# A change to a kernel

A Trainium2 kernel in raw Bass. Each change is traced through the code before it is run; then its result is given, and at the end why.

## The inputs

From the reference program:

~~~python
kernel_name = 'mk_adj_preln_d2_adj_r2_ce2e62'
_drawn_inputs = setup_inputs
def setup_inputs(seed: int=0):
    np.random.seed(seed)
    _w = jnp.asarray
    def _rec_inputs():
        import jax
        import jax.numpy as jnp
        _gk = jax.random.key(seed)
        x = -0.0005207 + 1.001 * jax.random.normal(jax.random.fold_in(_gk, 1), (4096, 128), jnp.float32)
        _w = (1.0 + jnp.arange(4096, dtype=jnp.float32)) ** (-0.5)
        _w = _w / _w.mean()
        _pij = jnp.clip(0.00195312 * _w[:, None] * _w[None, :], 0.0, 1.0)
        _a = jax.random.uniform(jax.random.fold_in(_gk, 2), (4096, 4096)) < _pij
        _a = jnp.logical_or(_a, jnp.eye(4096, dtype=bool))
        _af = _a.astype(jnp.float32)
        _af = _af * jax.random.uniform(jax.random.fold_in(_gk, 3), (4096, 4096), jnp.float32, 0.05, 1)
        adj = _af
        return (x, adj)
    x, adj = _rec_inputs()
    def _L0_gnn_setup():
        import jax, jax.numpy as jnp
        import numpy as np
        N = 8192
        IN_DIM = 128
        OUT_DIM = 128
        def _message(X, A, W):
            deg = jnp.sum(A, axis=1, keepdims=True)
            A_norm = A / jnp.where(deg > 0, deg, 1.0)
            return A_norm @ X @ W
        key = jax.random.key(seed)
        k1, k2, k3, k4 = jax.random.split(key, 4)
        X = jax.random.normal(k1, (N, IN_DIM), dtype=jnp.float32)
        A = jax.random.uniform(k2, (N, N), dtype=jnp.float32)
        W_in = jax.random.normal(k3, (IN_DIM, OUT_DIM), dtype=jnp.float32) / np.sqrt(IN_DIM)
        W_out = jax.random.normal(k4, (IN_DIM, OUT_DIM), dtype=jnp.float32) / np.sqrt(IN_DIM)
        return {'X': X, 'A': A, 'W_in': W_in, 'W_out': W_out}
    _L0_gnn_all = _L0_gnn_setup()
    _L0_gnn_in = {k: v for k, v in _L0_gnn_all.items() if k in ('W_in', 'W_out')}
    del _L0_gnn_all
    def _L1_gnn_setup():
        import jax, jax.numpy as jnp
        import numpy as np
        N = 8192
        U = 128
        AVG_DEGREE = 32
        key = jax.random.key(seed)
        kx, ka, kw = jax.random.split(key, 3)
        x = jax.random.normal(kx, (N, U), dtype=jnp.float32)
        adj = (jax.random.uniform(ka, (N, N)) < AVG_DEGREE / N).astype(jnp.float32)
        W = jax.random.normal(kw, (U, U), dtype=jnp.float32) * 0.05
        b = jnp.zeros((U,), dtype=jnp.float32)
        return {'x': x, 'adj': adj, 'W': W, 'b': b}
    _L1_gnn_all = _L1_gnn_setup()
    _L1_gnn_in = {k: v for k, v in _L1_gnn_all.items() if k in ('W', 'b')}
    del _L1_gnn_all
    return {'x': x, 'adj': adj, 'L0_gnn_W_in': _L0_gnn_in['W_in'], 'L0_gnn_W_out': _L0_gnn_in['W_out'], 'L1_gnn_W': _L1_gnn_in['W'], 'L1_gnn_b': _L1_gnn_in['b']}
def setup_inputs(seed=0):
    import zlib
    import numpy as np
    out = dict(_drawn_inputs(seed))
    spreads = {'L1_gnn_b': (0.0, 0.1)}
    factors = {}
    for name, (base, spread) in spreads.items():
        noise = np.random.default_rng([zlib.crc32(name.encode()), seed]).standard_normal(out[name].shape)
        drawn = base * np.exp(spread * noise) if base else spread * noise
        out[name] = jnp.asarray(drawn.astype(out[name].dtype))
    for name, factor in factors.items():
        out[name] = (out[name] * factor).astype(out[name].dtype)
    return out
~~~

## The kernel

This version passes the check below. Parts that the changes do not touch are left out, as marked.

~~~python
from contextlib import ExitStack
import concourse.bass as bass
from concourse import mybir
F32, F32R = mybir.dt.float32, mybir.dt.float32r
ACT = mybir.ActivationFunctionType
ALU = mybir.AluOpType
AX = mybir.AxisListType
N = 4096
D = 128
P = 128
NQ, R = 4, 32
SPAN = 1024
HALF = 512
ITERS = N // SPAN
NCX = SPAN // P
C = N // P
STRIPS = HALF // R
QCOLS = SPAN // NQ
PIECES = 2 * C // NCX
UPP = 4
UNITS = PIECES * UPP
PASS_UNITS = ITERS * UNITS
SLOTS = 4
TDEPTH = 4
SLOT_OF = (0, 2, 3, 1)
LEAD = 2
DVE_NORMS = (0, 4)
WHOLE = UNITS // 2
LOAD = 16 * NQ
EPS = 1e-5
def blocks_after(u):
    return (u - 1,) * (u > 0) + (u,) * (u == UNITS - 1)
def gnn_kernel(nc, x, adj, w_in, w_out, w_sage, bias, out):
    ctx = ExitStack()
    with ctx:
        def sb(name, shape, dt=F32):
            return ctx.enter_context(nc.sbuf_tensor(name, shape, dt))
        def bank(name):
            return ctx.enter_context(nc.psum_tensor(name, [P, HALF], F32))
        def sem(name):
            return ctx.enter_context(nc.semaphore(name))
        raw = sb("raw", [P, SLOTS, STRIPS * QCOLS])
        turned = sb("turned", [P, TDEPTH, 2, HALF])
        high = sb("high", [P, 4, HALF], F32R)
        low = sb("low", [P, 4, HALF], F32R)
        h_full = sb("h_full", [P, C, D])
        h_high = sb("h_high", [P, C, D], F32R)
        h_low = sb("h_low", [P, C, D], F32R)
        y_full = sb("y_full", [P, C // 2, D])
        y_high = sb("y_high", [P, C // 2, D], F32R)
        y_low = sb("y_low", [P, C // 2, D], F32R)
        x2 = sb("x2", [P, C, D])
# ... lines 53 to 78 left out
        half_sum = [bank("half_sum0"), bank("half_sum1")]
# ... lines 80 to 90 left out
        slot_in = [sem(f"slot_in{i}") for i in range(SLOTS)]
        unit_turned = sem("unit_turned")
# ... lines 93 to 95 left out
        unit_used = sem("unit_used")
        natural_used = sem("natural_used")
# ... lines 98 to 101 left out
        project_read = sem("project_read")
# ... lines 103 to 108 left out
        x_added = sem("x_added")
        x_scaled = sem("x_scaled")
# ... lines 111 to 113 left out
        y_ready = sem("y_ready")
        swish_ready = sem("swish_ready")
        sum_ready = sem("sum_ready")
        stored = sem("stored")
        block = ctx.enter_context(nc.Block())
        def turned_slot(unit):
            return unit % TDEPTH
        def natural_block(b):
            return raw[:, 2 * (b // 4 % 2) + 1, SPAN * (b % 4):SPAN * (b % 4 + 1)]
        def split_free(ps, unit):
            return unit - 1 if ps == 0 else unit - 3
        def splits(ps, v, u):
            before = ps * PASS_UNITS + v * UNITS + u
            return before if ps == 0 or (ps == 1 and isinstance(v, int) and v == 0 and u < WHOLE) else before - WHOLE
        def splits_of_kind(ps, v, u):
            before = ps * (PASS_UNITS // 2) + v * (UNITS // 2) + u // 2
            return before if ps == 0 else before - WHOLE // 2
        def whole_unit(ps, v, u):
            return ps == 1 and isinstance(v, int) and v == 0 and u < WHOLE
        def wait_unless_none(eng, sem_, value):
            if not isinstance(value, int) or value > 0:
                eng.wait_ge(sem_, value)
        def load_x_spans(eng, at, spans):
            for k in spans:
                for q in range(NQ):
                    r0 = SPAN * k + QCOLS * q
                    eng.dma_start(x_rows[at][R * q:R * (q + 1), NCX * k:NCX * (k + 1), :],
                                  x[r0:r0 + QCOLS, :].rearrange("(c r) d -> r c d", r=R)).then_inc(x_in[k], 16)
        @block.sync
        def _(sp):
            def load_turned(e, v, slot):
                h, k = divmod(e, C // NCX)
                for q in range(NQ):
                    src = adj[bass.ds(v * SPAN + h * HALF, HALF), SPAN * k + QCOLS * q:SPAN * k + QCOLS * (q + 1)]
                    sp.dma_start(raw[R * q:R * (q + 1), slot, :].rearrange("p (g x) -> p g x", g=STRIPS),
                                 src.rearrange("(g s) x -> s g x", s=R)).then_inc(slot_in[slot], 16)
            def load_natural(i, v):
                e, part = divmod(i, 2)
                k, hh = divmod(e, 2)
                dst = raw[:, 2 * (e % 2) + 1, 2 * SPAN * part:2 * SPAN * (part + 1)]
                for q in (1, 2, 3, 0):
                    r0 = SPAN * k + QCOLS * q + P * hh + 2 * R * part
                    src = adj[r0:r0 + 2 * R, bass.ds(v * SPAN, SPAN)]
                    sp.dma_start(dst[R * q:R * (q + 1), :].rearrange("p (j x) -> p j x", j=2),
                                 src.rearrange("(j r) x -> r j x", r=R)).then_inc(natural_in[i % SLOTS], 16)
            def load_x(at, spans):
                load_x_spans(sp, at, spans)
            def pass0(v, first=None):
                for e in range(PIECES):
                    n = v * PIECES + e
                    if not isinstance(n, int) or n >= 2:
                        sp.wait_ge(unit_turned, (n - 1) * UPP)
                    load_turned(e, v, 2 * (e % 2))
                    for i in (2 * e, 2 * e + 1):
                        if first is not None and e == 0:
                            load_x(0, (2 + i,))
                        wait_unless_none(sp, natural_used, v * C + 2 * i - 6)
                        load_natural(i, v)
                    if first is not None and e == 0:
                        first()
            def store(v, g):
                sp.wait_ge(sum_ready, v * 2 + g + 1)
                for q in range(NQ):
                    sp.dma_start(out[bass.ds(v * SPAN + QCOLS * q + P * g, P), :].rearrange("(j r) d -> r j d", r=R),
                                 x2[R * q:R * (q + 1), bass.ds(v * NCX + 4 * g, 4), :]).then_inc(stored, 16)
            def later_pass(ps, v, stores):
                for e in range(PIECES):
                    if ps == 1 and isinstance(v, int) and v == 0 and e < SLOTS:
                        if e == 0:
                            sp.wait_ge(unit_turned, PASS_UNITS - UPP)
                        elif e == 1:
                            sp.wait_ge(natural_used, ITERS * C - 4)
                            load_x(1, range(C // NCX))
                            sp.wait_ge(unit_turned, PASS_UNITS)
                        elif e == 2:
                            sp.wait_ge(natural_used, ITERS * C)
                        else:
                            sp.wait_ge(x_added, C)
                    else:
                        sp.wait_ge(unit_turned, ps * PASS_UNITS + v * UNITS + (e - 3) * UPP)
                    load_turned(e, v, SLOT_OF[e % SLOTS])
                    if stores and e == 6:
                        store(v - 1, 0)
                        store(v - 1, 1)
            def load_weights():
                for dst, src in ((w_in_sb, w_in), (w_out_sb, w_out), (w_sage_sb, w_sage)):
                    sp.dma_start(dst[:, :], src).then_inc(w_loaded, 16)
                for j in range(4):
                    sp.dma_start(bias_row[:, j, :], bias.rearrange("(a d) -> a d", a=1)).then_inc(w_loaded, 16)
            load_x(0, (0, 1))
            pass0(0, load_weights)
# ... lines 205 to 211 left out
            store(ITERS - 1, 1)
            sp.wait_ge(stored, 2 * ITERS * LOAD)
        @block.vector
        def _(dve):
            steps = [0]
            def step(ins):
                steps[0] += 1
                ins.then_inc(dve_step, 1)
            def settle():
                dve.wait_ge(dve_step, steps[0])
            def turn(ps, v, u):
                unit = ps * PASS_UNITS + v * UNITS + u
                e, w = divmod(u, UPP)
                if ps == 0:
                    slot, loads = 2 * (e % 2), v * (PIECES // 2) + e // 2 + 1
                else:
                    slot = SLOT_OF[e % SLOTS]
                    loads = (ITERS * PIECES // 2 * (slot % 2 == 0)
                             + ((ps - 1) * ITERS + v) * (PIECES // SLOTS) + e // SLOTS + 1)
                if w == 0:
                    dve.wait_ge(slot_in[slot], loads * LOAD)
                wait_unless_none(dve, unit_used, unit - TDEPTH + 1)
                src = raw[:, slot, :].rearrange("p (g x) -> p g x", g=STRIPS)[:, :, 64 * w:64 * (w + 1)]
                dst = turned[:, turned_slot(u), :, :].rearrange("p c (g s) -> p g c s", s=R)
                nc.vector.transpose(dst, src).then_inc(unit_turned, 1)
            def split_low(ps, v, u):
                unit = ps * PASS_UNITS + v * UNITS + u
                dve.wait_ge(high_ready, splits(ps, v, u) + 1)
                wait_unless_none(dve, unit_used, split_free(ps, unit))
                t = turned[:, turned_slot(u), :, :]
                if ps == 0:
                    nc.vector.tensor_tensor(low[:, 0:2, :], t, high[:, 0:2, :].bitcast(F32),
                                            ALU.subtract).then_inc(low_ready, 1)
                else:
                    nc.vector.tensor_tensor(low[:, u % 4, :], t[:, 1, :], high[:, u % 4, :].bitcast(F32),
                                            ALU.subtract).then_inc(low_ready, 1)
            def stage_half(v, h):
                dve.wait_ge(unit_used, v * UNITS + (h + 1) * (UNITS // 2))
                if h == 0:
                    wait_unless_none(dve, project_done, v * 4)
                nc.vector.tensor_copy(stage[:, 0, :, 2 * h:2 * h + 2, :].rearrange("p c q s -> p q c s"),
                                      half_sum[h][:, :].rearrange("p (q c s) -> p q c s", q=2, s=R)
                                      ).then_inc(half_staged, 1)
            def keep_project(v, g):
                dve.wait_ge(project_done, v * 4 + g + 1)
                dst = (x2 if g < 2 else p2)[:, :, :].rearrange("p c d -> p (c d)")
                nc.vector.tensor_copy(dst[:, bass.ds(v * SPAN + (g % 2) * HALF, HALF)],
                                      project[g % 2][:, :]).then_inc(project_read, 1)
            def split_natural(v, b):
                dve.wait_ge(row_summed, v * C + b + 1)
                nc.vector.tensor_tensor(nat_low[:, b % 2, :], natural_block(b), nat_high[:, b % 2, :].bitcast(F32),
                                        ALU.subtract).then_inc(nat_low_ready, 1)
            def turn_ahead(ps, v, u):
                turn(ps, *((v, u) if u < UNITS else (v + 1, u - UNITS)))
# ... lines 266 to 278 left out
                    if u in hooks:
                        hooks[u]()
            def moments(src, call):
                g, side = call % ITERS, call % 2
                for j in range(NCX):
                    step(nc.vector.bn_stats(stats[:, j, :], src[:, NCX * g + j, :]))
                settle()
                for j in range(NCX):
                    step(nc.vector.bn_aggr(mean_var[:, j, :], stats[:, j, :]))
                settle()
                if call >= 2:
                    dve.wait_ge(h_written, call - 1)
                nc.vector.tensor_scalar(var[:, side, :], mean_var[:, :, 1], EPS, None, ALU.add).then_inc(var_ready, 1)
            def norm_scale(src, call):
                g, side = call % ITERS, call % 2
                dve.wait_ge(std_ready, call + 1)
                step(nc.vector.reciprocal(inv_std[:, side, :], std[:, side, :]))
                settle()
                if call not in DVE_NORMS:
                    nc.vector.scalar_tensor_tensor(out=shift[:, side, :], in0=mean_var[:, :, 0], scalar=-1.0,
                                                   in1=inv_std[:, side, :], op0=ALU.mult, op1=ALU.mult
                                                   ).then_inc(scale_ready, 1)
                    return
                if call == ITERS:
                    dve.wait_ge(unit_used, PASS_UNITS)
                    dve.wait_ge(natural_used, ITERS * C)
                for j in range(NCX):
                    ins = nc.vector.tensor_scalar(h_full[:, NCX * g + j, :], src[:, NCX * g + j, :],
                                                  mean_var[:, j, 0:1], inv_std[:, side, j:j + 1],
                                                  ALU.subtract, ALU.mult)
                ins.then_inc(scale_ready, 1)
                dve.wait_ge(scale_ready, call + 1)
            def first_moments(g):
                dve.wait_ge(x_in[g], LOAD)
                moments(x_rows[0], g)
            def second_norm(g):
                blocks = range(NCX * g, NCX * (g + 1))
                if g == 0:
                    dve.wait_ge(x_in[g], 2 * LOAD)
                    for c in blocks:
                        nc.vector.scalar_tensor_tensor(out=x2[:, c, :], in0=x2[:, c, :], scalar=inv_deg[:, 0, c:c + 1],
                                                       in1=x_rows[1][:, c, :], op0=ALU.mult, op1=ALU.add
                                                       ).then_inc(x_added, 1)
                dve.wait_ge(x_added, NCX * (g + 1))
                dve.wait_ge(project_read, 4 * (g + 1))
                for c in blocks:
                    step(nc.vector.scalar_tensor_tensor(out=x2[:, c, :], in0=p2[:, c, :], scalar=inv_deg[:, 1, c:c + 1],
                                                        in1=x2[:, c, :], op0=ALU.mult, op1=ALU.add))
                settle()
                moments(x2, ITERS + g)
                norm_scale(x2, ITERS + g)
            def split_bias():
                dve.wait_ge(bias_high_ready, 1)
                nc.vector.tensor_tensor(bias_low[:, :], bias_row[:, 0, :], bias_parts[0:1, 0, :].bitcast(F32),
                                        ALU.subtract).then_inc(bias_low_ready, 1)
            nc.vector.memset(ones[:, :].bitcast(F32), 1.0).then_inc(ones_set, 1)
            first_moments(0)
            norm_scale(x_rows[0], 0)
# ... lines 337 to 341 left out
            def next_norm():
                norm_scale(x_rows[0], 2)
                first_moments(3)
            pass0(0, None, {0: next_norm, 2: lambda: norm_scale(x_rows[0], 3), 18: split_bias})
            with dve.Fori(1, ITERS) as v:
                pass0(v, v - 1)
            dve.wait_ge(row_summed, ITERS * C)
            dve.wait_ge(high_ready, PASS_UNITS)
            step(nc.vector.tensor_reduce(deg[:, 0, :], row_part[:, :].rearrange("p (v c) -> p c v", c=C),
# ... lines 351 to 361 left out
            settle()
            nc.vector.reciprocal(inv_deg[:, :, :], deg[:, :, :]).then_inc(deg_ready, 1)
            dve.wait_ge(deg_ready, 1)
            second_norm(0)
            turn(1, 0, 2)
            turn(1, 0, 3)
            second_norm(1)
            def keep_last(z):
                keep_project(ITERS - 1, 2 * z)
                keep_project(ITERS - 1, 2 * z + 1)
            def finish_y(v):
                for g in range(2):
                    dve.wait_ge(y_high_ready, v * 2 + g + 1)
                    nc.vector.tensor_tensor(y_low[:, bass.ds(v * 4 + 2 * g, 2), :],
                                            small[:, g, 0:2 * D].rearrange("p (c d) -> p c d", d=D),
                                            y_high[:, bass.ds(v * 4 + 2 * g, 2), :].bitcast(F32),
                                            ALU.subtract).then_inc(y_ready, 1)
            def finish_out(v):
                for g in range(2):
                    dve.wait_ge(swish_ready, v * 2 + g + 1)
                    place = x2[:, bass.ds(v * NCX + 4 * g, 4), :]
                    nc.vector.tensor_tensor(place, small[:, g, :].rearrange("p (c d) -> p c d", d=D), place,
                                            ALU.add).then_inc(sum_ready, 1)
            def later_pass(ps, v, finish, turned_before=LEAD, hooks={}, last=False):
                for u in range(UNITS):
                    if u % 2 == 0 and not whole_unit(ps, v, u):
                        split_low(ps, v, u)
                    if u + LEAD >= turned_before and not (last and u + LEAD >= UNITS):
                        turn_ahead(ps, v, u + LEAD)
                    if finish is not None and u == 10:
                        finish()
                    if u in hooks:
                        hooks[u]()
# ... lines 395 to 405 left out
        def _(pool):
            def low_parts(ps, v, hooks={}):
                for u in range(1, UNITS, 2):
                    if u in hooks:
                        hooks[u]()
                    if whole_unit(ps, v, u):
                        continue
                    unit = ps * PASS_UNITS + v * UNITS + u
                    pool.wait_ge(high_ready, splits(ps, v, u) + 1)
                    wait_unless_none(pool, unit_used, split_free(ps, unit))
                    if ps == 0:
                        nc.gpsimd.tensor_tensor(low[:, 2:4, :], turned[:, turned_slot(u), :, :],
                                                high[:, 2:4, :].bitcast(F32), ALU.subtract).then_inc(pool_low_ready, 1)
                        pool.wait_ge(row_summed, v * C + u + 1)
                        nc.gpsimd.tensor_tensor(nat_low[:, u % 2, :], natural_block(u),
                                                nat_high[:, u % 2, :].bitcast(F32),
                                                ALU.subtract).then_inc(pool_nat_low_ready, 1)
                    else:
                        nc.gpsimd.tensor_tensor(low[:, u % 4, :], turned[:, turned_slot(u), 1, :],
                                                high[:, u % 4, :].bitcast(F32), ALU.subtract).then_inc(pool_low_ready, 1)
            def low_h(call):
                pool.wait_ge(h_high_ready, call + 1)
                group = slice(NCX * (call % ITERS), NCX * (call % ITERS + 1))
                nc.gpsimd.tensor_tensor(h_low[:, group, :], h_full[:, group, :], h_high[:, group, :].bitcast(F32),
                                        ALU.subtract).then_inc(h_ready, 1)
            def add_x(g):
                pool.wait_ge(x_in[g], 2 * LOAD)
                if g == ITERS - 1:
                    pool.wait_ge(project_read, 4 * ITERS - 2)
                for c in range(NCX * g, NCX * (g + 1)):
                    nc.gpsimd.tensor_scalar(x2[:, c, :], x2[:, c, :], inv_deg[:, 0, c:c + 1], 0.0,
                                            ALU.mult, ALU.add).then_inc(x_scaled, 1)
                pool.wait_ge(x_scaled, NCX * g)
                group = slice(NCX * g, NCX * (g + 1))
                nc.gpsimd.tensor_tensor(x2[:, group, :], x2[:, group, :], x_rows[1][:, group, :],
                                        ALU.add).then_inc(x_added, NCX)
            low_h(0)
            low_parts(0, 0, {3: lambda: low_h(1), 5: lambda: low_h(2), 9: lambda: low_h(3)})
            with pool.Fori(1, ITERS) as v:
                low_parts(0, v)
            pool.wait_ge(deg_ready, 1)
            for g in range(1, ITERS):
                pool.wait_ge(x_added, NCX)
                add_x(g)
                if g >= 2:
                    low_h(ITERS + g - 2)
            low_h(2 * ITERS - 2)
            low_h(2 * ITERS - 1)
            for ps in (1, 2):
                low_parts(ps, 0)
                with pool.Fori(1, ITERS) as v:
                    low_parts(ps, v)
        @block.scalar
        def _(act):
            def split_high(ps, v, u):
                if whole_unit(ps, v, u):
                    return
                unit = ps * PASS_UNITS + v * UNITS + u
                act.wait_ge(unit_turned, unit + 1)
                wait_unless_none(act, unit_used, split_free(ps, unit))
                t = turned[:, turned_slot(u), :, :]
                if ps == 0:
                    h, c = divmod(2 * u, C)
                    for j in range(2):
                        ins = nc.scalar.activation(
                            high[:, 2 * (u % 2) + j, :], t[:, j, :], ACT.Copy,
                            accum_out=col_part[:, bass.ds(v * 2 * C + h * C + c + j, 1)])
                    ins.then_inc(high_ready, 1)
                else:
                    nc.scalar.activation(high[:, u % 4, :], t[:, 1, :], ACT.Copy).then_inc(high_ready, 1)
            def sum_rows(v, b):
                if b % 2 == 0:
                    act.wait_ge(natural_in[b // 2 % SLOTS], (v * (C // 2 // SLOTS) + b // 8 + 1) * LOAD)
                wait_unless_none(act, natural_used, v * C + b - 1)
                nc.scalar.activation(nat_high[:, b % 2, :], natural_block(b), ACT.Copy,
                                     accum_out=row_part[:, bass.ds(v * C + b, 1)]).then_inc(row_summed, 1)
            def stage_panel(v):
                act.wait_ge(natural_used, (v + 1) * C)
                for h in range(2):
                    nc.scalar.activation(stage[:, 1, :, 2 * h:2 * h + 2, :].rearrange("p c q s -> p q c s"),
                                         panel_sum[h][:, :].rearrange("p (q c s) -> p q c s", q=2, s=R),
                                         ACT.Copy).then_inc(panel_staged, 1)
            def take_root(call):
                act.wait_ge(var_ready, call + 1)
                nc.scalar.activation(std[:, call % 2, :], var[:, call % 2, :], ACT.Sqrt).then_inc(std_ready, 1)
            def write_h(call):
                g, side = call % ITERS, call % 2
                src = x_rows[0] if call < ITERS else x2
                act.wait_ge(scale_ready, call + 1)
                group = slice(NCX * g, NCX * (g + 1))
                if call in DVE_NORMS:
                    nc.scalar.activation(h_full[:, group, :], h_full[:, group, :], ACT.Relu).then_inc(h_written, 1)
                else:
                    for j in range(NCX):
                        c = NCX * g + j
                        ins = nc.scalar.activation(h_full[:, c, :], src[:, c, :], ACT.Relu,
                                                   bias=shift[:, side, j:j + 1], scale=inv_std[:, side, j:j + 1])
                    ins.then_inc(h_written, 1)
                act.wait_ge(h_written, call + 1)
                nc.scalar.activation(h_high[:, group, :], h_full[:, group, :], ACT.Copy).then_inc(h_high_ready, 1)
            def pass0(v, prev, hooks={}):
                for u in range(UNITS):
                    split_high(0, v, u)
                    if prev is not None and u == 1:
                        stage_panel(prev)
                    for b in blocks_after(u):
                        sum_rows(v, b)
                    if u in hooks:
                        hooks[u]()
            def split_bias():
                act.wait_ge(w_loaded, 7 * 16)
                nc.scalar.activation(bias_parts[0:1, :, :], bias_row[:, :, :], ACT.Copy).then_inc(bias_high_ready, 1)
                act.wait_ge(bias_low_ready, 1)
                for j in range(4):
                    act.dma_start(bias_parts[1:2, j, :].bitcast(F32), bias_low[:, :].bitcast(F32)).then_inc(bias_ready, 16)
            def next_h(call):
                write_h(call)
                take_root(call + 1)
# ... lines 524 to 529 left out
            write_h(ITERS)
            act.wait_ge(project_done, 4 * (ITERS - 1))
            act.wait_ge(unit_used, PASS_UNITS)
            nc.scalar.activation(stage[:, 0, :, 2:4, :].rearrange("p c q s -> p q c s"),
                                 half_sum[1][:, :].rearrange("p (q c s) -> p q c s", q=2, s=R),
                                 ACT.Copy).then_inc(half_staged, 1)
            stage_panel(ITERS - 1)
            for call in range(ITERS + 1, 2 * ITERS):
                take_root(call)
                write_h(call)
            def stage_half(ps, v, h):
                act.wait_ge(unit_used, (ps * ITERS + v) * UNITS + (h + 1) * (UNITS // 2))
                act.wait_ge(project_done, 4 * ITERS + ((ps - 1) * ITERS + v) * 2)
                nc.scalar.activation(late_stage[:, :, 2 * h:2 * h + 2, :].rearrange("p c q s -> p q c s"),
                                     half_sum[h][:, :].rearrange("p (q c s) -> p q c s", q=2, s=R),
                                     ACT.Copy).then_inc(half_staged, 1)
            def swish_y(v):
                for g in range(2):
                    act.wait_ge(project_done, 4 * ITERS + v * 2 + g + 1)
                    z = project[g][:, :].rearrange("p (b two d) -> p b two d", two=2, d=D)
                    nc.scalar.activation(y_full[:, bass.ds(v * 4 + 2 * g, 2), :], z[:, :, 0, :], ACT.Silu)
                    nc.scalar.activation(small[:, g, 0:2 * D].rearrange("p (c d) -> p c d", d=D), z[:, :, 1, :],
                                         ACT.Silu)
                    nc.scalar.activation(y_high[:, bass.ds(v * 4 + 2 * g, 2), :], z[:, :, 1, :],
                                         ACT.Silu).then_inc(y_high_ready, 1)
            def swish_out(v):
                for g in range(2):
                    act.wait_ge(project_done, 6 * ITERS + v * 2 + g + 1)
                    act.wait_ge(y_ready, 2 * ITERS)
                    nc.scalar.activation(small[:, g, :], project[g][:, :], ACT.Silu).then_inc(swish_ready, 1)
            def later_pass(ps, v, prev, swish):
                for u in range(UNITS):
                    split_high(ps, v, u)
                    if prev is not None and u == 3:
                        stage_half(prev[0], prev[1], 1)
                    if prev is not None and u == 8:
                        swish()
                    if u == 19:
                        stage_half(ps, v, 0)
# ... lines 569 to 577 left out
        def _(pe):
            def turned_unit(ps, v, u):
                unit = ps * PASS_UNITS + v * UNITS + u
                h, c = divmod(2 * u, C)
                if u % (UNITS // 2) == 0:
                    wait_unless_none(pe, half_staged, (ps * ITERS + v) * 2 + h - 1)
                acc = half_sum[h][:, :]
                if whole_unit(ps, v, u):
                    pe.wait_ge(unit_turned, unit + 1)
                    for j in range(2):
                        ins = nc.tensor.matmul(acc, h_full[:, c + j, :], turned[:, turned_slot(u), j, :],
                                               start=c + j == 0, stop=c + j == C - 1)
                    return ins
                pe.wait_ge(high_ready, splits(ps, v, u) + 1)
                if ps == 0:
                    parts = [(h_high[:, c + j, :], h_low[:, c + j, :], 2 * (u % 2) + j) for j in range(2)]
                elif ps == 1:
                    parts = [(h_high[:, c + 1, :], h_low[:, c + 1, :], u % 4)]
                    nc.tensor.matmul(acc, h_full[:, c, :], turned[:, turned_slot(u), 0, :], start=c == 0, stop=False)
                else:
                    parts = [(y_high[:, c // 2, :], y_low[:, c // 2, :], u % 4)]
                    nc.tensor.matmul(acc, y_full[:, c // 2, :], turned[:, turned_slot(u), 0, :],
                                     start=c == 0, stop=False)
                for hh, hl, s in parts:
                    nc.tensor.matmul(acc, hh, high[:, s, :], start=ps == 0 and c == 0 and s % 2 == 0, stop=False)
                    nc.tensor.matmul(acc, hl, high[:, s, :], start=False, stop=False)
                pe.wait_ge((low_ready, pool_low_ready)[u % 2], splits_of_kind(ps, v, u) + 1)
                for hh, hl, s in parts:
                    ins = nc.tensor.matmul(acc, hh, low[:, s, :], start=False,
                                           stop=c == C - 2 and s == parts[-1][2])
                return ins
            def natural(v, b):
                if b == 0:
                    wait_unless_none(pe, panel_staged, v * 2)
                halves = [(panel_sum[hh][:, :], slice(HALF * hh, HALF * (hh + 1))) for hh in range(2)]
                pe.wait_ge(row_summed, v * C + b + 1)
                for acc, half in halves:
                    nc.tensor.matmul(acc, h_high[:, b, :], nat_high[:, b % 2, half], start=b == 0, stop=False)
                for acc, half in halves:
                    nc.tensor.matmul(acc, h_low[:, b, :], nat_high[:, b % 2, half], start=False, stop=False)
                pe.wait_ge((nat_low_ready, pool_nat_low_ready)[b % 2], v * (C // 2) + b // 2 + 1)
                for acc, half in halves:
                    ins = nc.tensor.matmul(acc, h_high[:, b, :], nat_low[:, b % 2, half], start=False, stop=b == C - 1)
                ins.then_inc(natural_used, 1)
            def weights0(v, z):
                pe.wait_ge(half_staged, v * 2 + 2)
                pe.wait_ge(panel_staged, v * 2 + 2)
                for g in range(2):
                    if z == 1:
                        pe.wait_ge(project_read, v * 4 + g + 1)
                    for j in range(4):
                        ins = nc.tensor.matmul(project[g][:, D * j:D * (j + 1)],
                                               stage[:, z, 4 * g + j, :, :].rearrange("p q s -> p (q s)"),
                                               (w_in_sb if z == 0 else w_out_sb)[:, :], start=True, stop=True)
                    ins.then_inc(project_done, 1)
            def later_weights(ps, v):
                pe.wait_ge(half_staged, (ps * ITERS + v) * 2 + 2)
                for g in range(2):
                    pe.wait_ge(*((project_read, 4 * ITERS) if ps == 1 else (y_high_ready, 2 * ITERS)))
                    nc.tensor.matmul(project[g][:, :], ones[:, :], bias_parts[:, :, :].rearrange("p j d -> p (j d)"),
                                     start=True, stop=False)
                    for j in range(4):
                        ins = nc.tensor.matmul(project[g][:, D * j:D * (j + 1)],
                                               late_stage[:, 4 * g + j, :, :].rearrange("p q s -> p (q s)"),
                                               w_sage_sb[:, :], start=False, stop=j == 3)
                    ins.then_inc(project_done, 1)
            def pass0(v, prev):
                for u in range(UNITS):
                    if u < UNITS // 2 and isinstance(v, int) and u % 4 == 0:
                        pe.wait_ge(h_ready, u // 4 + 1)
                    ins = turned_unit(0, v, u)
                    ins.then_inc(unit_used, 1)
                    for b in blocks_after(u):
                        natural(v, b)
                    if prev is not None and u in (9, 13):
                        weights0(prev, (u - 9) // 4)
            pass0(0, None)
            pe.wait_ge(w_loaded, 7 * 16)
            pe.wait_ge(ones_set, 1)
            pe.wait_ge(bias_ready, 4 * 16)
            with pe.Fori(1, ITERS) as v:
                pass0(v, v - 1)
            def later_pass(ps, v, prev):
                for u in range(UNITS):
                    if whole_unit(ps, v, u) and u % 4 == 0:
                        pe.wait_ge(h_written, ITERS + u // 4 + 1)
                    if isinstance(v, int) and ps == 1 and v == 0 and u == WHOLE:
                        pe.wait_ge(h_ready, 2 * ITERS)
                    if isinstance(v, int) and ps == 2 and v == 0 and u < UNITS // 2 and u % 4 == 0:
                        pe.wait_ge(y_ready, 2 * (u // 4 + 1))
                    ins = turned_unit(ps, v, u)
                    ins.then_inc(unit_used, 1)
                    if prev is not None and u == 4:
                        later_weights(*prev)
                    if isinstance(v, int) and ps == 1 and v == 0 and u in (1, 3):
                        weights0(ITERS - 1, u // 2)
# ... lines 674 to 680 left out
_INS = ["x", "adj", "L0_gnn_W_in", "L0_gnn_W_out", "L1_gnn_W", "L1_gnn_b"]
def kernel(**inputs):
# ... lines 683 to 688 left out
    for name in _INS:
        a = _np.ascontiguousarray(inputs[name])
        arrays[f"in_{name}_dram"] = a
        args.append(nc.dram_tensor(f"in_{name}_dram", a.shape, _mybir.dt.from_np(a.dtype), kind="ExternalInput").ap())
    args.append(nc.dram_tensor("out_0_dram", (4096, 128), _mybir.dt.float32, kind="ExternalOutput").ap())
# ... lines 694 to 697 left out
~~~

## The check

Each version is built for the chip and then run in the instruction-level simulator with its race detector on. The run must end, and the outputs must be finite and agree with the reference within bounds. A version can fail by a data race, a semaphore race, a deadlock, NaN or inf, wrong values, a read of memory that it has not written, or a refusal by the build. The simulator fills memory that was never written with NaN and refuses most reads of bytes that still belong to an earlier tile. The race detector takes semaphore waits and drains, with what follows from them, as order. Queue order serves between TensorE's matmuls and transposes, except in the row-tile case below; on another engine it does not order a compute instruction's write after an earlier compute instruction's read, whatever the distance. It also counts as data races, when nothing orders them, two engines on one PSUM bank and 32-partition quadrant, reads included; two matmuls from different row tiles of one tiling mode into one bank and quadrant; and two Pool instructions in which different Q7 cores both read or both write the same 16 partitions, the cores being counted from each operand's start partition. A wait on an engine's compute instruction covers its earlier compute instructions. Most reads of SBUF or PSUM bytes last written under another tensor's name are refused, padding included.

## Change 1, to the kernel above

~~~diff
--- before.py
+++ after.py
@@ -22,12 +22,19 @@
 PASS_UNITS = ITERS * UNITS
 SLOTS = 4
 TDEPTH = 4
-SLOT_OF = (0, 2, 3, 1)
+ORDER = ((0, 1, 2, 3), (2, 3, 1, 0), (0, 1, 2, 3))
+SLOT_OF = ((0, 2, 0, 2), (0, 2, 3, 1), (1, 3, 0, 2))
 LEAD = 2
 DVE_NORMS = (0, 4)
 WHOLE = UNITS // 2
 LOAD = 16 * NQ
 EPS = 1e-5
+def rows_of(ps, v):
+    return v if ps == 1 else v * -1 + (ITERS - 1)
+def half_of(ps, p):
+    return 1 - p if ps == 1 else p
+def block_at(ps, c):
+    return NCX * ORDER[ps][c // NCX] + c % NCX
 def blocks_after(u):
     return (u - 1,) * (u > 0) + (u,) * (u == UNITS - 1)
 def gnn_kernel(nc, x, adj, w_in, w_out, w_sage, bias, out):
@@ -118,6 +125,8 @@
         block = ctx.enter_context(nc.Block())
         def turned_slot(unit):
             return unit % TDEPTH
+        def span_of(call):
+            return ORDER[call // ITERS][call % ITERS]
         def natural_block(b):
             return raw[:, 2 * (b // 4 % 2) + 1, SPAN * (b % 4):SPAN * (b % 4 + 1)]
         def split_free(ps, unit):
@@ -141,10 +150,10 @@
                                   x[r0:r0 + QCOLS, :].rearrange("(c r) d -> r c d", r=R)).then_inc(x_in[k], 16)
         @block.sync
         def _(sp):
-            def load_turned(e, v, slot):
-                h, k = divmod(e, C // NCX)
-                for q in range(NQ):
-                    src = adj[bass.ds(v * SPAN + h * HALF, HALF), SPAN * k + QCOLS * q:SPAN * k + QCOLS * (q + 1)]
+            def load_turned(ps, e, v):
+                h, k, slot = half_of(ps, e // SLOTS), ORDER[ps][e % SLOTS], SLOT_OF[ps][e % SLOTS]
+                for q in (1, 2, 3, 0):
+                    src = adj[bass.ds(rows_of(ps, v) * SPAN + h * HALF, HALF), SPAN * k + QCOLS * q:SPAN * k + QCOLS * (q + 1)]
                     sp.dma_start(raw[R * q:R * (q + 1), slot, :].rearrange("p (g x) -> p g x", g=STRIPS),
                                  src.rearrange("(g s) x -> s g x", s=R)).then_inc(slot_in[slot], 16)
             def load_natural(i, v):
@@ -153,7 +162,7 @@
                 dst = raw[:, 2 * (e % 2) + 1, 2 * SPAN * part:2 * SPAN * (part + 1)]
                 for q in (1, 2, 3, 0):
                     r0 = SPAN * k + QCOLS * q + P * hh + 2 * R * part
-                    src = adj[r0:r0 + 2 * R, bass.ds(v * SPAN, SPAN)]
+                    src = adj[r0:r0 + 2 * R, bass.ds(rows_of(0, v) * SPAN, SPAN)]
                     sp.dma_start(dst[R * q:R * (q + 1), :].rearrange("p (j x) -> p j x", j=2),
                                  src.rearrange("(j r) x -> r j x", r=R)).then_inc(natural_in[i % SLOTS], 16)
             def load_x(at, spans):
@@ -163,7 +172,7 @@
                     n = v * PIECES + e
                     if not isinstance(n, int) or n >= 2:
                         sp.wait_ge(unit_turned, (n - 1) * UPP)
-                    load_turned(e, v, 2 * (e % 2))
+                    load_turned(0, e, v)
                     for i in (2 * e, 2 * e + 1):
                         if first is not None and e == 0:
                             load_x(0, (2 + i,))
@@ -173,25 +182,24 @@
                         first()
             def store(v, g):
                 sp.wait_ge(sum_ready, v * 2 + g + 1)
+                k = rows_of(2, v)
                 for q in range(NQ):
-                    sp.dma_start(out[bass.ds(v * SPAN + QCOLS * q + P * g, P), :].rearrange("(j r) d -> r j d", r=R),
-                                 x2[R * q:R * (q + 1), bass.ds(v * NCX + 4 * g, 4), :]).then_inc(stored, 16)
+                    sp.dma_start(out[bass.ds(k * SPAN + QCOLS * q + P * g, P), :].rearrange("(j r) d -> r j d", r=R),
+                                 x2[R * q:R * (q + 1), bass.ds(k * NCX + 4 * g, 4), :]).then_inc(stored, 16)
             def later_pass(ps, v, stores):
                 for e in range(PIECES):
-                    if ps == 1 and isinstance(v, int) and v == 0 and e < SLOTS:
-                        if e == 0:
-                            sp.wait_ge(unit_turned, PASS_UNITS - UPP)
-                        elif e == 1:
-                            sp.wait_ge(natural_used, ITERS * C - 4)
-                            load_x(1, range(C // NCX))
-                            sp.wait_ge(unit_turned, PASS_UNITS)
-                        elif e == 2:
-                            sp.wait_ge(natural_used, ITERS * C)
-                        else:
-                            sp.wait_ge(x_added, C)
+                    first = isinstance(v, int) and e < SLOTS
+                    if first and (ps == 2 or e < 2):
+                        continue
+                    if first and e == 2:
+                        sp.wait_ge(natural_used, ITERS * C - 4)
+                        load_x(1, ORDER[1])
+                        sp.wait_ge(natural_used, ITERS * C)
+                    elif first:
+                        sp.wait_ge(x_added, C)
                     else:
                         sp.wait_ge(unit_turned, ps * PASS_UNITS + v * UNITS + (e - 3) * UPP)
-                    load_turned(e, v, SLOT_OF[e % SLOTS])
+                    load_turned(ps, e, v)
                     if stores and e == 6:
                         store(v - 1, 0)
                         store(v - 1, 1)
@@ -222,12 +230,12 @@
             def turn(ps, v, u):
                 unit = ps * PASS_UNITS + v * UNITS + u
                 e, w = divmod(u, UPP)
+                slot = SLOT_OF[ps][e % SLOTS]
                 if ps == 0:
-                    slot, loads = 2 * (e % 2), v * (PIECES // 2) + e // 2 + 1
+                    loads = v * (PIECES // 2) + e // 2 + 1
                 else:
-                    slot = SLOT_OF[e % SLOTS]
-                    loads = (ITERS * PIECES // 2 * (slot % 2 == 0)
-                             + ((ps - 1) * ITERS + v) * (PIECES // SLOTS) + e // SLOTS + 1)
+                    loads = ((ITERS * PIECES // 2 - 1) * (slot % 2 == 0)
+                             + ((ps - 1) * ITERS + v) * (PIECES // SLOTS) + e // SLOTS + 1 - (ps == 2))
                 if w == 0:
                     dve.wait_ge(slot_in[slot], loads * LOAD)
                 wait_unless_none(dve, unit_used, unit - TDEPTH + 1)
@@ -255,7 +263,7 @@
             def keep_project(v, g):
                 dve.wait_ge(project_done, v * 4 + g + 1)
                 dst = (x2 if g < 2 else p2)[:, :, :].rearrange("p c d -> p (c d)")
-                nc.vector.tensor_copy(dst[:, bass.ds(v * SPAN + (g % 2) * HALF, HALF)],
+                nc.vector.tensor_copy(dst[:, bass.ds(rows_of(0, v) * SPAN + (g % 2) * HALF, HALF)],
                                       project[g % 2][:, :]).then_inc(project_read, 1)
             def split_natural(v, b):
                 dve.wait_ge(row_summed, v * C + b + 1)
@@ -279,7 +287,7 @@
                     if u in hooks:
                         hooks[u]()
             def moments(src, call):
-                g, side = call % ITERS, call % 2
+                g, side = span_of(call), call % 2
                 for j in range(NCX):
                     step(nc.vector.bn_stats(stats[:, j, :], src[:, NCX * g + j, :]))
                 settle()
@@ -290,7 +298,7 @@
                     dve.wait_ge(h_written, call - 1)
                 nc.vector.tensor_scalar(var[:, side, :], mean_var[:, :, 1], EPS, None, ALU.add).then_inc(var_ready, 1)
             def norm_scale(src, call):
-                g, side = call % ITERS, call % 2
+                g, side = span_of(call), call % 2
                 dve.wait_ge(std_ready, call + 1)
                 step(nc.vector.reciprocal(inv_std[:, side, :], std[:, side, :]))
                 settle()
@@ -311,22 +319,24 @@
             def first_moments(g):
                 dve.wait_ge(x_in[g], LOAD)
                 moments(x_rows[0], g)
-            def second_norm(g):
+            def second_norm(i):
+                g = span_of(ITERS + i)
                 blocks = range(NCX * g, NCX * (g + 1))
-                if g == 0:
+                if i == 0:
                     dve.wait_ge(x_in[g], 2 * LOAD)
                     for c in blocks:
                         nc.vector.scalar_tensor_tensor(out=x2[:, c, :], in0=x2[:, c, :], scalar=inv_deg[:, 0, c:c + 1],
                                                        in1=x_rows[1][:, c, :], op0=ALU.mult, op1=ALU.add
                                                        ).then_inc(x_added, 1)
-                dve.wait_ge(x_added, NCX * (g + 1))
-                dve.wait_ge(project_read, 4 * (g + 1))
+                dve.wait_ge(x_added, NCX * (i + 1))
+                if g == rows_of(0, ITERS - 1):
+                    dve.wait_ge(project_read, 4 * ITERS)
                 for c in blocks:
                     step(nc.vector.scalar_tensor_tensor(out=x2[:, c, :], in0=p2[:, c, :], scalar=inv_deg[:, 1, c:c + 1],
                                                         in1=x2[:, c, :], op0=ALU.mult, op1=ALU.add))
                 settle()
-                moments(x2, ITERS + g)
-                norm_scale(x2, ITERS + g)
+                moments(x2, ITERS + i)
+                norm_scale(x2, ITERS + i)
             def split_bias():
                 dve.wait_ge(bias_high_ready, 1)
                 nc.vector.tensor_tensor(bias_low[:, :], bias_row[:, 0, :], bias_parts[0:1, 0, :].bitcast(F32),
@@ -379,7 +389,7 @@
             def finish_out(v):
                 for g in range(2):
                     dve.wait_ge(swish_ready, v * 2 + g + 1)
-                    place = x2[:, bass.ds(v * NCX + 4 * g, 4), :]
+                    place = x2[:, bass.ds(rows_of(2, v) * NCX + 4 * g, 4), :]
                     nc.vector.tensor_tensor(place, small[:, g, :].rearrange("p (c d) -> p c d", d=D), place,
                                             ALU.add).then_inc(sum_ready, 1)
             def later_pass(ps, v, finish, turned_before=LEAD, hooks={}, last=False):
@@ -425,17 +435,18 @@
                                                 high[:, u % 4, :].bitcast(F32), ALU.subtract).then_inc(pool_low_ready, 1)
             def low_h(call):
                 pool.wait_ge(h_high_ready, call + 1)
-                group = slice(NCX * (call % ITERS), NCX * (call % ITERS + 1))
+                group = slice(NCX * span_of(call), NCX * (span_of(call) + 1))
                 nc.gpsimd.tensor_tensor(h_low[:, group, :], h_full[:, group, :], h_high[:, group, :].bitcast(F32),
                                         ALU.subtract).then_inc(h_ready, 1)
-            def add_x(g):
+            def add_x(i):
+                g = span_of(ITERS + i)
                 pool.wait_ge(x_in[g], 2 * LOAD)
-                if g == ITERS - 1:
+                if g == rows_of(0, ITERS - 1):
                     pool.wait_ge(project_read, 4 * ITERS - 2)
                 for c in range(NCX * g, NCX * (g + 1)):
                     nc.gpsimd.tensor_scalar(x2[:, c, :], x2[:, c, :], inv_deg[:, 0, c:c + 1], 0.0,
                                             ALU.mult, ALU.add).then_inc(x_scaled, 1)
-                pool.wait_ge(x_scaled, NCX * g)
+                pool.wait_ge(x_scaled, NCX * i)
                 group = slice(NCX * g, NCX * (g + 1))
                 nc.gpsimd.tensor_tensor(x2[:, group, :], x2[:, group, :], x_rows[1][:, group, :],
                                         ALU.add).then_inc(x_added, NCX)
@@ -444,11 +455,11 @@
             with pool.Fori(1, ITERS) as v:
                 low_parts(0, v)
             pool.wait_ge(deg_ready, 1)
-            for g in range(1, ITERS):
-                pool.wait_ge(x_added, NCX)
-                add_x(g)
-                if g >= 2:
-                    low_h(ITERS + g - 2)
+            pool.wait_ge(x_added, NCX)
+            for i in range(1, ITERS):
+                add_x(i)
+                if i >= 2:
+                    low_h(ITERS + i - 2)
             low_h(2 * ITERS - 2)
             low_h(2 * ITERS - 1)
             for ps in (1, 2):
@@ -489,7 +500,7 @@
                 act.wait_ge(var_ready, call + 1)
                 nc.scalar.activation(std[:, call % 2, :], var[:, call % 2, :], ACT.Sqrt).then_inc(std_ready, 1)
             def write_h(call):
-                g, side = call % ITERS, call % 2
+                g, side = span_of(call), call % 2
                 src = x_rows[0] if call < ITERS else x2
                 act.wait_ge(scale_ready, call + 1)
                 group = slice(NCX * g, NCX * (g + 1))
@@ -537,11 +548,12 @@
             for call in range(ITERS + 1, 2 * ITERS):
                 take_root(call)
                 write_h(call)
-            def stage_half(ps, v, h):
-                act.wait_ge(unit_used, (ps * ITERS + v) * UNITS + (h + 1) * (UNITS // 2))
+            def stage_half(ps, v, p):
+                h = half_of(ps, p)
+                act.wait_ge(unit_used, (ps * ITERS + v) * UNITS + (p + 1) * (UNITS // 2))
                 act.wait_ge(project_done, 4 * ITERS + ((ps - 1) * ITERS + v) * 2)
                 nc.scalar.activation(late_stage[:, :, 2 * h:2 * h + 2, :].rearrange("p c q s -> p q c s"),
-                                     half_sum[h][:, :].rearrange("p (q c s) -> p q c s", q=2, s=R),
+                                     half_sum[p][:, :].rearrange("p (q c s) -> p q c s", q=2, s=R),
                                      ACT.Copy).then_inc(half_staged, 1)
             def swish_y(v):
                 for g in range(2):
@@ -582,21 +594,24 @@
                 if u % (UNITS // 2) == 0:
                     wait_unless_none(pe, half_staged, (ps * ITERS + v) * 2 + h - 1)
                 acc = half_sum[h][:, :]
+                blocks = [block_at(ps, c), block_at(ps, c + 1)]
                 if whole_unit(ps, v, u):
                     pe.wait_ge(unit_turned, unit + 1)
                     for j in range(2):
-                        ins = nc.tensor.matmul(acc, h_full[:, c + j, :], turned[:, turned_slot(u), j, :],
+                        ins = nc.tensor.matmul(acc, h_full[:, blocks[j], :], turned[:, turned_slot(u), j, :],
                                                start=c + j == 0, stop=c + j == C - 1)
                     return ins
                 pe.wait_ge(high_ready, splits(ps, v, u) + 1)
                 if ps == 0:
-                    parts = [(h_high[:, c + j, :], h_low[:, c + j, :], 2 * (u % 2) + j) for j in range(2)]
+                    parts = [(h_high[:, blocks[j], :], h_low[:, blocks[j], :], 2 * (u % 2) + j) for j in range(2)]
                 elif ps == 1:
-                    parts = [(h_high[:, c + 1, :], h_low[:, c + 1, :], u % 4)]
-                    nc.tensor.matmul(acc, h_full[:, c, :], turned[:, turned_slot(u), 0, :], start=c == 0, stop=False)
+                    parts = [(h_high[:, blocks[1], :], h_low[:, blocks[1], :], u % 4)]
+                    nc.tensor.matmul(acc, h_full[:, blocks[0], :], turned[:, turned_slot(u), 0, :],
+                                     start=c == 0, stop=False)
                 else:
-                    parts = [(y_high[:, c // 2, :], y_low[:, c // 2, :], u % 4)]
-                    nc.tensor.matmul(acc, y_full[:, c // 2, :], turned[:, turned_slot(u), 0, :],
+                    place = blocks[0] // 2
+                    parts = [(y_high[:, place, :], y_low[:, place, :], u % 4)]
+                    nc.tensor.matmul(acc, y_full[:, place, :], turned[:, turned_slot(u), 0, :],
                                      start=c == 0, stop=False)
                 for hh, hl, s in parts:
                     nc.tensor.matmul(acc, hh, high[:, s, :], start=ps == 0 and c == 0 and s % 2 == 0, stop=False)
~~~

### Trace

1. Hunks in order.
- Constants: `ORDER`, per-pass `SLOT_OF`, and the helpers `rows_of`, `half_of`, `block_at`; later `span_of`.
- `load_turned`: takes pass, e, v; row span reversed in passes 0 and 2; halves swapped in pass 1; `raw` slots, `slot_in`.
- `load_natural`: columns at `rows_of(0, v)`. `store`: rows and x2 blocks at `rows_of(2, v)`.
- SP `later_pass`: skips e 0,1 of pass 1 and e 0..3 of pass 2 at v=0; a new wait at e=2.
- `turn`: new `loads` counts. `keep_project`, `moments`, `norm_scale`, `second_norm`, `finish_out`: new span index.
- Pool `low_h`, `add_x`; ACT `write_h`, `stage_half`; PE `turned_unit` block indices.

2. Pass 0 to 1 reuse. Pass 0 runs v=0..3 with spans 3,2,1,0, so its last trip is span 0. Pass 0 piece e has h=e//4, k=e%4, slots 0,2,0,2. The last pieces, e=6,7, hold half 1, columns k=2 (slot 0) and k=3 (slot 2) of span 0. Pass 1, v=0: `rows_of(1,0)`=0, `half_of(1,0)`=1, k=`ORDER[1]`=(2,3,1,0), slots (0,2,3,1). Pieces 0 and 1 are therefore span 0, half 1, columns 2 and 3 in slots 0 and 2: exactly the resident bytes. The skip is a real reuse.

3. Pass 1 to 2. Pass 1's v=3 is span 3; p=1 gives half 0; pieces 4..7 hold k=2,3,1,0 in slots 0,2,3,1. Pass 2, v=0: span 3, half 0, k=0,1,2,3 with `SLOT_OF[2]`=(1,3,0,2). k=0 is slot 1, k=1 slot 3, k=2 slot 0, k=3 slot 2. All four match.

4. `slot_in` counts. Pass 0 loads slots 0 and 2 four times a v, 16 in total. In pass 1 slot 0 at v=0, e=0: (16-1)+0+0+1=16, already met. At e=4: 17, the first new load. v=3, e=4: 15+6+1+1=23. Loads by then: 16 plus 7 (eight less the skipped one) is 23. Slot 3 at v=0, e=2: 0+0+1=1; v=3, e=6: 8. Pass 2, v=0, slot 1 at e=0: (4+0)*2+0+1-1=8, the last of pass 1. Slot 0 at e=2: 15+8+0+1-1=23, met. e=4, slot 1: 9, the first new one. v=3, e=6, slot 0: 15+14+1=30+1-1=30; loads are 23+7=30. Every count agrees.

5. SP overwrite waits. Pass 1, v=0, e=4 goes to slot 0 after `unit_turned` 128+4=132 with PASS_UNITS=4*32=128 (C=32, NCX=8, PIECES=8, UNITS=32). Unit turned 132 covers piece 0, which reads slot 0. General rule: piece e reuses the slot of e-4, turned at (e-3)*4. Pass 2, v=0, e=4: 256+4, and slot 1 was read by pass 2 piece 0. Pass 2, v=1, e=0: 256+32-12=276=256+20, covering pieces 0..4; the slot of e=4 is slot 1. Pass 1, v=1, e=0 likewise. This closes.

6. Slots 1 and 3 at the boundary. e=2 writes slot 3 after `natural_used` ITERS*C=128; all natural blocks are consumed by PE, whose completion follows the nat_low producers and nat_high readers. e=3 writes slot 1 after `x_added` C=32. Is `x_rows` an alias of raw? Its definition is in left-out lines 53 to 78; `load_x(1, ...)` used to wait for ITERS*C-4 naturals, and slot 1 used to wait for x_added, which suggests `x_rows[1]` lies in raw slot 1. The old order also placed load_x after the same ITERS*C-4 wait, with nothing more needed for it. The last four naturals are blocks 28..31, with b//4%2=1, slot 3; slot 1's blocks 24..27 are used at 124. So load into slot 1 is safe, and the place is unchanged.

7. Is SP in a cycle? Old code waited PASS_UNITS-UPP for slot 0; that load is gone. `x_in` per span is indexed by k, four DMAs each, wait 2*LOAD=128; ORDER only changes issue order. x_added needs project_read of all but the last two; at e=3 SP waits for x_added 32, from DVE 8 and Pool 24. Pool's g is ORDER[1][1..3]=3,1,0. i=3 gives g=0, equal to `rows_of(0,3)`=0, so it waits project_read 14, from the final weights0 z=0. PE issues `weights0(3, 0)` at u=1 and z=1 at u=3 of pass 1. Those need turned units 0..3 of pass 1 and h_written ITERS+1.

8. Pass 1's first units: u=0..3 need `h_written` 5, that is call 4, span 2. PE block_at(1,0)=8*2=16, written by write_h(4) with span_of(4)=2. DVE `second_norm(0)` has g=2; it needs x_in[2], x_added 8, and no project_read wait as g is not 0. p2 and x2 for span 2 came from keep_project with v=1 (rows 2), done on DVE long before. Does a DVE wait cover that write? DVE's read of its own x2 must rest on a wait. `keep_project` increments project_read; the old `project_read` wait of 4*(g+1) at g=0 has been dropped, and the span-2 results have counts 5..8.

9. Is project_read up to 8 awaited elsewhere on DVE? Between keep_project at v=1 and `second_norm(0)` DVE waits on `row_summed`, `high_ready`, `unit_used`. weights0(v, z=1) on PE waits project_read v*4+g+1, so PE work at v=2 (project_done for z=1, g=0) follows DVE's count 4*2+1=9; DVE then waits project_done 11 in keep_project(2,2). "A wait on an engine's compute instruction covers its earlier compute instructions", so counts 5..8 are carried back through PE by `dve.wait_ge(project_done, ...)`. For v=2's own z=1 outputs (g=2,3: counts 11,12; span 1), PE's weights0(3,0), u=1 of pass 1, is later; span 1 is norm i=2.

10. Spans on DVE by i: i=0 span 2, i=1 span 3 (v=0), i=2 span 1 (v=2), i=3 span 0 (v=3, waits 16). For i=2, p2 counts 11,12 need order. `second_norm(1)` is followed by `keep_last(z)`, which waits project_done 13 and 15 from PE weights0(3,·); z=1 waits project_read 13 and 14 before its matmuls. DVE's keep_project(3,2) waits project_done 15, from after project_read 13, covering 12. `keep_last(1)`'s place is in hooks of later_pass in left-out lines, as are second_norm(2) and (3).

11. If second_norm(2) is hooked before keep_last(1), does anything still order counts 11 and 12? It waits `x_added` 24. Pool's i=2 add adds span 1 and has no project_read wait at g=1. But Pool waits `deg_ready`, which DVE increments on the `reciprocal` after those keep_project instructions, and DVE itself does `dve.wait_ge(deg_ready, 1)`. A wait on an engine's compute instruction covers its earlier compute instructions, so all of DVE's pass 0 writes, p2 and x2 alike, are ordered for DVE and Pool by that one wait. This closes the removed waits.

12. Pool's span-0 read of x2 waits 14 = keep_project(3,0) and (3,1), so x2 rows 0 are present; p2 waits 16 on DVE. Placement in time: formerly span 3 was the last at i=3 and now span 0 is also i=3, so hook order gives the same progress. `x_added` was NCX*(g+1), now NCX*(i+1). Pool `x_scaled` is NCX*i: 8,16,24, matching eight increments per call. Moving `pool.wait_ge(x_added, NCX)` out of the loop loses nothing: it was constant at 8, and the DVE increments reach 8 before Pool's own. But on x_added, can value 16 be met by differing increments? Pool adds only after observing 8, so no.

13. write_h order against PE. u=4 waits h_written 6 (call 5, span 3) and block_at(1,8)=24: span 3. u=8: span 1, u=12: span 0. u=16 waits h_ready 8. `write_h(ITERS)` overwrites h_full span 2, guarded by DVE waiting unit_used 128 and natural_used 128. h_low through `low_h(call)` uses the same span_of. `write_h` for calls 5..7 follows write_h(4) behind those.

14. `stage_half` in pass 1: p=0 (half_sum[0]) holds half 1, and goes to late_stage q 2:4. Adjacent columns: late_stage [c, q, s], h picks q pairs, so rows of half 1 land rightly; PE writes half_sum by u, index h=p. Counts use p. In pass 0, DVE's `stage_half` uses half 0 first, and `half_of(0,p)`=p: consistent.

15. y and out. Pass 1 v is span v, so y blocks v*4+2g stand. Pass 2 uses `block_at(2,c)`=c. store and finish_out both use span 3-v; later stores from left-out lines call store(ITERS-1, ·), giving span 0. Under Fori, `v * -1 + 3` is a register expression in bass.ds, with a negative multiplier; nothing in the printed lines settles its lowering, but it is written deliberately as an affine form.

16. DVE `turn_ahead` crossing passes: slot comes from `SLOT_OF[ps]`, with `divmod(u, UPP)` over the wrapped u. The turns of pass 2's first units from pass 1's tail are in left-out lines; as slots are found from ps, they depend on nothing else. Pass 2 reading slot 1 at e=0 needs count 8 of pass 1, already waited by pass 1 piece 7.

17. Does reuse read a slot already overwritten? Pass 1 v=3's last piece writes; SP's next write to slot 1 is pass 2 e=4, after unit 260. Slots 3, 0, 2 follow at 264, 268, 272. SP's stores wait for sum_ready.

18. Forecast: counts, resident bytes, spans and halves all agree. The riskiest new access is DVE reading p2 span 1 without a project_read wait, closed by `dve.wait_ge(deg_ready, 1)`. The residual risks are the negative register expression and the unseen hooks. A pass is expected.

Verdict before the run: it passes the check (chance of passing: 80 in 100).

### Result

The version deadlocked.

~~~text
DeadlockException: Deadlock detected!
simulate(): machine quiescent with 22 timeline(s) still parked — deadlock:
  Core 0: DVE waits for SP, SP waits for PE, PE waits for DVE.
  The program has branches, so an instruction said to be still to come may never run.
  Core 0: DVE is stuck at I-7705 (FusedRegOps, just before kernel.py:244): slot_in0 (Sem115) is 1024 a
~~~

## Trying a fix

The message, cut after 1024, has DVE parked at a transpose of `turn` on `slot_in0`. 1024 is 16 loads of LOAD=64, all that pass 0 gives slot 0. `turn_ahead` wraps v=3, u=30 to `turn(0, 4, 0)`, whose count is 16+0+1=17, or 1088. Piece 0 of pass 1 used to supply load 17; `if first and (ps == 2 or e < 2)` now skips it. SP then needs `natural_used` from PE, which needs DVE. The same wrap from pass 1, likely inside a register loop, would read slot 0 at count 24 of 23, where pass 2 needs slot 1 at count 8. No affine count or fixed slot serves both wraps. The repair must turn each trip's first units under its own pass; doing so at trip starts also covers the unprinted calls and keeps the reuse.

~~~diff
--- before.py
+++ after.py
@@ -271,5 +271,6 @@
                                         ALU.subtract).then_inc(nat_low_ready, 1)
             def turn_ahead(ps, v, u):
-                turn(ps, *((v, u) if u < UNITS else (v + 1, u - UNITS)))
+                if u < UNITS:
+                    turn(ps, v, u)
             def pass0(v, prev, hooks={}):
                 for u in range(UNITS):
@@ -355,5 +356,9 @@
             pass0(0, None, {0: next_norm, 2: lambda: norm_scale(x_rows[0], 3), 18: split_bias})
             with dve.Fori(1, ITERS) as v:
+                for u in range(LEAD):
+                    turn(0, v, u)
                 pass0(v, v - 1)
+            for u in range(LEAD):
+                turn(1, 0, u)
             dve.wait_ge(row_summed, ITERS * C)
             dve.wait_ge(high_ready, PASS_UNITS)
@@ -394,4 +399,7 @@
                                             ALU.add).then_inc(sum_ready, 1)
             def later_pass(ps, v, finish, turned_before=LEAD, hooks={}, last=False):
+                if not whole_unit(ps, v, 0):
+                    for u in range(LEAD):
+                        turn(ps, v, u)
                 for u in range(UNITS):
                     if u % 2 == 0 and not whole_unit(ps, v, u):
~~~

Every unit is still turned once and in order: pass 1 starts at count 16 of slot 0, pass 2 at count 8 of slot 1, both reached. The `unit_used` waits still guard each turned slot, and SP needs no early turn of a next trip. The risks are unprinted calls that turn a first unit themselves, and a hidden race in the reordered spans. The first turns before `pass0(0, ...)` are likely among the left-out lines. A pass is more likely than not. Chance of passing: 77 in 100.

The patched version passed the check.

The run confirms that DVE's wait is now met and that the check passes; the patched version was not run on a chip. The call of `turn_ahead` in DVE's `pass0` stands in left-out lines 266 to 278, so the wrap at u=30 is inferred from `LEAD`, from the count 1024 in the message and from the patch. It does not test the pass 1 to pass 2 hunk alone, whose register loop was guessed. The patch cures the fault and keeps the skipped loads, but gives up look-ahead across trips, also between trips of one pass, where no load is skipped. "must turn" and "No affine count or fixed slot" overstate: SP's skip branch could complete the count, with `ORDER[2]` and `SLOT_OF[2]` starting at the resident slot 0 and PE's `y_ready` waits changed to suit that order.

## Why change 1 failed

A counted wait that looks ahead names the increment of one particular load. The rule comes from the code: the increment that would satisfy the wait stands behind it, since the next load of that slot is piece 4's, which waits for `unit_turned` 132. Before the change the two branches of `turn` agreed at the seam, and SP really made the load. A chip would hang likewise (not run); the Trainium skill's page on hangs names unsatisfiable semaphore waits as a cause.

The trace in hindsight. Step 4 went wrong first. It took "slot 0 at v=0, e=0: (16-1)+0+0+1=16, already met" from the pass 1 branch of `turn`, without checking under which `ps` that unit is turned. Its sums hold in the branches they use; what is false is "Every count agrees". The printed `turn(1, 0, 2)` and `turn(1, 0, 3)` hinted that units 0 and 1 were turned earlier, by pass 0's last trip. Step 16 reached the place and closed it falsely: "slots are found from ps, they depend on nothing else". But `turn_ahead` kept `ps` and passed `v + 1`.

Step 3's match of resident pieces is right, but it missed the slot through which pass 2's first units would be addressed if pass 1's tail turned them. Step 16's "already waited by pass 1 piece 7" is true of pass 2's own branch, but it does not give the slot or count that such a look-ahead asks for. Step 18's "counts, resident bytes, spans and halves all agree" is false for the counts. Step 7 asked about a cycle on SP yet examined `x_in`, `x_added` and `project_read`, not the count DVE expects from the skipped load.

To carry over. When a change skips a load whose semaphore is counted, evaluate every waiter's formula at the pass boundary with the arguments the look-ahead really passes, including `v + 1` under the old pass. Check that the slot is the one that holds the next pass's bytes, and that the count covers their load and can be reached without the skipped one.
